# Narrow first and last tiles, with several steps packed into one PSUM use and one product slot

A Trainium2 kernel in raw Bass, reviewed for correctness before it was run.

## The reference

~~~python
import numpy as np
import jax
import jax.numpy as jnp
def _softmax(x, axis=-1):
    return jax.nn.softmax(x, axis=axis)
def _gelu(x):
    return jax.nn.gelu(x, approximate=True)
def _silu(x):
    return jax.nn.silu(x)
def _sigmoid(x):
    return jax.nn.sigmoid(x)
def _layernorm(x, axis=-1, eps=1e-05):
    m = jnp.mean(x, axis=axis, keepdims=True)
    v = jnp.var(x, axis=axis, keepdims=True)
    return (x - m) / jnp.sqrt(v + eps)
def _scatter_add(tgt, idx, src, axis=0):
    return tgt.at[idx].add(src)
def _segment_sum(src, seg, n):
    return jax.ops.segment_sum(src, seg, n)
kernel_name = 'mk_dlrm_tower_d1_rec_r8_a5f555'
def setup_inputs(seed: int=0):
    np.random.seed(seed)
    _w = jnp.asarray
    def _rec_inputs():
        import jax
        import jax.numpy as jnp
        _tk = jax.random.key(seed)
        dense_ctx = jax.random.normal(jax.random.fold_in(_tk, 190), (2048, 16), jnp.float32)
        ids = jnp.stack([jax.random.randint(jax.random.fold_in(_tk, 200 + f), (2048,), 0, v, jnp.int32) for f, v in enumerate([1000, 125000, 1250, 12500, 12500, 1250, 1000, 1000, 12500, 12500, 125000, 12500, 125000, 12500, 1250, 1000, 1250, 1250, 12500, 1000, 12500, 1000, 1000, 1000, 1000, 1000, 1250, 1250, 1000, 1000, 1000, 1000])], axis=1)
        tbl_0 = 0.05 * jax.random.normal(jax.random.fold_in(_tk, 500 + 0), (1000, 64), jnp.float32)
        tbl_1 = 0.05 * jax.random.normal(jax.random.fold_in(_tk, 500 + 1), (125000, 64), jnp.float32)
        tbl_2 = 0.05 * jax.random.normal(jax.random.fold_in(_tk, 500 + 2), (1250, 64), jnp.float32)
        tbl_3 = 0.05 * jax.random.normal(jax.random.fold_in(_tk, 500 + 3), (12500, 64), jnp.float32)
        tbl_4 = 0.05 * jax.random.normal(jax.random.fold_in(_tk, 500 + 4), (12500, 64), jnp.float32)
        tbl_5 = 0.05 * jax.random.normal(jax.random.fold_in(_tk, 500 + 5), (1250, 64), jnp.float32)
        tbl_6 = 0.05 * jax.random.normal(jax.random.fold_in(_tk, 500 + 6), (1000, 64), jnp.float32)
        tbl_7 = 0.05 * jax.random.normal(jax.random.fold_in(_tk, 500 + 7), (1000, 64), jnp.float32)
        tbl_8 = 0.05 * jax.random.normal(jax.random.fold_in(_tk, 500 + 8), (12500, 64), jnp.float32)
        tbl_9 = 0.05 * jax.random.normal(jax.random.fold_in(_tk, 500 + 9), (12500, 64), jnp.float32)
        tbl_10 = 0.05 * jax.random.normal(jax.random.fold_in(_tk, 500 + 10), (125000, 64), jnp.float32)
        tbl_11 = 0.05 * jax.random.normal(jax.random.fold_in(_tk, 500 + 11), (12500, 64), jnp.float32)
        tbl_12 = 0.05 * jax.random.normal(jax.random.fold_in(_tk, 500 + 12), (125000, 64), jnp.float32)
        tbl_13 = 0.05 * jax.random.normal(jax.random.fold_in(_tk, 500 + 13), (12500, 64), jnp.float32)
        tbl_14 = 0.05 * jax.random.normal(jax.random.fold_in(_tk, 500 + 14), (1250, 64), jnp.float32)
        tbl_15 = 0.05 * jax.random.normal(jax.random.fold_in(_tk, 500 + 15), (1000, 64), jnp.float32)
        tbl_16 = 0.05 * jax.random.normal(jax.random.fold_in(_tk, 500 + 16), (1250, 64), jnp.float32)
        tbl_17 = 0.05 * jax.random.normal(jax.random.fold_in(_tk, 500 + 17), (1250, 64), jnp.float32)
        tbl_18 = 0.05 * jax.random.normal(jax.random.fold_in(_tk, 500 + 18), (12500, 64), jnp.float32)
        tbl_19 = 0.05 * jax.random.normal(jax.random.fold_in(_tk, 500 + 19), (1000, 64), jnp.float32)
        tbl_20 = 0.05 * jax.random.normal(jax.random.fold_in(_tk, 500 + 20), (12500, 64), jnp.float32)
        tbl_21 = 0.05 * jax.random.normal(jax.random.fold_in(_tk, 500 + 21), (1000, 64), jnp.float32)
        tbl_22 = 0.05 * jax.random.normal(jax.random.fold_in(_tk, 500 + 22), (1000, 64), jnp.float32)
        tbl_23 = 0.05 * jax.random.normal(jax.random.fold_in(_tk, 500 + 23), (1000, 64), jnp.float32)
        tbl_24 = 0.05 * jax.random.normal(jax.random.fold_in(_tk, 500 + 24), (1000, 64), jnp.float32)
        tbl_25 = 0.05 * jax.random.normal(jax.random.fold_in(_tk, 500 + 25), (1000, 64), jnp.float32)
        tbl_26 = 0.05 * jax.random.normal(jax.random.fold_in(_tk, 500 + 26), (1250, 64), jnp.float32)
        tbl_27 = 0.05 * jax.random.normal(jax.random.fold_in(_tk, 500 + 27), (1250, 64), jnp.float32)
        tbl_28 = 0.05 * jax.random.normal(jax.random.fold_in(_tk, 500 + 28), (1000, 64), jnp.float32)
        tbl_29 = 0.05 * jax.random.normal(jax.random.fold_in(_tk, 500 + 29), (1000, 64), jnp.float32)
        tbl_30 = 0.05 * jax.random.normal(jax.random.fold_in(_tk, 500 + 30), (1000, 64), jnp.float32)
        tbl_31 = 0.05 * jax.random.normal(jax.random.fold_in(_tk, 500 + 31), (1000, 64), jnp.float32)
        _rk = jax.random.fold_in(_tk, 7)
        W_top1 = 0.0428746 * jax.random.normal(jax.random.fold_in(_tk, 801), (544, 512), jnp.float32)
        W_top2 = 0.0441942 * jax.random.normal(jax.random.fold_in(_tk, 802), (512, 256), jnp.float32)
        W_top3 = 0.0625 * jax.random.normal(jax.random.fold_in(_tk, 803), (256, 1), jnp.float32)
        b_top1 = jnp.zeros((512,), jnp.float32)
        b_top2 = jnp.zeros((256,), jnp.float32)
        return (dense_ctx, ids, tbl_0, tbl_1, tbl_2, tbl_3, tbl_4, tbl_5, tbl_6, tbl_7, tbl_8, tbl_9, tbl_10, tbl_11, tbl_12, tbl_13, tbl_14, tbl_15, tbl_16, tbl_17, tbl_18, tbl_19, tbl_20, tbl_21, tbl_22, tbl_23, tbl_24, tbl_25, tbl_26, tbl_27, tbl_28, tbl_29, tbl_30, tbl_31, W_top1, b_top1, W_top2, b_top2, W_top3)
    dense_ctx, ids, tbl_0, tbl_1, tbl_2, tbl_3, tbl_4, tbl_5, tbl_6, tbl_7, tbl_8, tbl_9, tbl_10, tbl_11, tbl_12, tbl_13, tbl_14, tbl_15, tbl_16, tbl_17, tbl_18, tbl_19, tbl_20, tbl_21, tbl_22, tbl_23, tbl_24, tbl_25, tbl_26, tbl_27, tbl_28, tbl_29, tbl_30, tbl_31, W_top1, b_top1, W_top2, b_top2, W_top3 = _rec_inputs()
    def _L0_rec_setup():
        import jax, jax.numpy as jnp
        import numpy as np
        B, F, D = (512, 32, 64)
        II, JJ = np.triu_indices(F, k=1)
        P = II.shape[0]
        key = jax.random.key(seed)
        kx, kk = jax.random.split(key)
        x = jax.random.normal(kx, (B, F, D), dtype=jnp.float32)
        kernels = jax.random.normal(kk, (P, D, D), dtype=jnp.float32) * 0.001
        return {'x': x, 'kernels': kernels}
    _L0_rec_all = _L0_rec_setup()
    _L0_rec_in = {k: v for k, v in _L0_rec_all.items() if k in ('kernels',)}
    del _L0_rec_all
    return {'dense_ctx': dense_ctx, 'ids': ids, 'tbl_0': tbl_0, 'tbl_1': tbl_1, 'tbl_2': tbl_2, 'tbl_3': tbl_3, 'tbl_4': tbl_4, 'tbl_5': tbl_5, 'tbl_6': tbl_6, 'tbl_7': tbl_7, 'tbl_8': tbl_8, 'tbl_9': tbl_9, 'tbl_10': tbl_10, 'tbl_11': tbl_11, 'tbl_12': tbl_12, 'tbl_13': tbl_13, 'tbl_14': tbl_14, 'tbl_15': tbl_15, 'tbl_16': tbl_16, 'tbl_17': tbl_17, 'tbl_18': tbl_18, 'tbl_19': tbl_19, 'tbl_20': tbl_20, 'tbl_21': tbl_21, 'tbl_22': tbl_22, 'tbl_23': tbl_23, 'tbl_24': tbl_24, 'tbl_25': tbl_25, 'tbl_26': tbl_26, 'tbl_27': tbl_27, 'tbl_28': tbl_28, 'tbl_29': tbl_29, 'tbl_30': tbl_30, 'tbl_31': tbl_31, 'W_top1': W_top1, 'b_top1': b_top1, 'W_top2': W_top2, 'b_top2': b_top2, 'W_top3': W_top3, 'L0_rec_kernels': _L0_rec_in['kernels']}
def reference(dense_ctx, ids, tbl_0, tbl_1, tbl_2, tbl_3, tbl_4, tbl_5, tbl_6, tbl_7, tbl_8, tbl_9, tbl_10, tbl_11, tbl_12, tbl_13, tbl_14, tbl_15, tbl_16, tbl_17, tbl_18, tbl_19, tbl_20, tbl_21, tbl_22, tbl_23, tbl_24, tbl_25, tbl_26, tbl_27, tbl_28, tbl_29, tbl_30, tbl_31, W_top1, b_top1, W_top2, b_top2, W_top3, L0_rec_kernels):
    import jax
    import jax.numpy as jnp
    def _L0_rec_ref(x, kernels):
        import jax, jax.numpy as jnp
        import numpy as np
        B, F, D = (512, 32, 64)
        II, JJ = np.triu_indices(F, k=1)
        P = II.shape[0]
        z = jnp.sum(x, axis=-1)
        xi = x[:, II, :]
        xj = x[:, JJ, :]
        outer = jnp.einsum('bpd,pde,bpe->bp', xi, kernels, xj)
        return jnp.concatenate([z, outer], axis=1)
    e = jnp.stack([tbl_0[ids[:, 0]], tbl_1[ids[:, 1]], tbl_2[ids[:, 2]], tbl_3[ids[:, 3]], tbl_4[ids[:, 4]], tbl_5[ids[:, 5]], tbl_6[ids[:, 6]], tbl_7[ids[:, 7]], tbl_8[ids[:, 8]], tbl_9[ids[:, 9]], tbl_10[ids[:, 10]], tbl_11[ids[:, 11]], tbl_12[ids[:, 12]], tbl_13[ids[:, 13]], tbl_14[ids[:, 14]], tbl_15[ids[:, 15]], tbl_16[ids[:, 16]], tbl_17[ids[:, 17]], tbl_18[ids[:, 18]], tbl_19[ids[:, 19]], tbl_20[ids[:, 20]], tbl_21[ids[:, 21]], tbl_22[ids[:, 22]], tbl_23[ids[:, 23]], tbl_24[ids[:, 24]], tbl_25[ids[:, 25]], tbl_26[ids[:, 26]], tbl_27[ids[:, 27]], tbl_28[ids[:, 28]], tbl_29[ids[:, 29]], tbl_30[ids[:, 30]], tbl_31[ids[:, 31]]], axis=1)
    z = _L0_rec_ref(e, L0_rec_kernels)
    z = z.reshape(z.shape[0], -1)
    h = jnp.concatenate([z, dense_ctx], axis=1)
    h = jnp.maximum(h @ W_top1 + b_top1, 0.0)
    h = jnp.maximum(h @ W_top2 + b_top2, 0.0)
    y = h @ W_top3
    return y
_drawn_inputs = setup_inputs
def setup_inputs(seed=0):
    import zlib
    import numpy as np
    out = dict(_drawn_inputs(seed))
    spreads = {'b_top1': (0.0, 0.1), 'b_top2': (0.0, 0.1)}
    factors = {'L0_rec_kernels': 64.0}
    for name, (base, spread) in spreads.items():
        noise = np.random.default_rng([zlib.crc32(name.encode()), seed]).standard_normal(out[name].shape)
        drawn = base * np.exp(spread * noise) if base else spread * noise
        out[name] = jnp.asarray(drawn.astype(out[name].dtype))
    for name, factor in factors.items():
        out[name] = (out[name] * factor).astype(out[name].dtype)
    return out
~~~

## The kernel before

This version passed the check below.

~~~python
import concourse.bass as bass
from concourse import mybir
from contextlib import ExitStack
P = 128
BATCH, FIELDS, DIM = 2048, 32, 64
DENSE = 16
N1, N2 = 512, 256
COUPLES = FIELDS // 2
TILE = 512
WIDTHS = [256, 256, 512, 512, 512]
TILES = len(WIDTHS)
GATHER_SLOTS = 8
XT_SLOTS = 20
FIRST_EXTRA = XT_SLOTS
EXTRAS = 4
Y_SLOTS = 3
GROUP = 4
PROD_SLOTS = 2 * GROUP
SETS = COUPLES // 4
QUADRANTS = 4
STRIPS = 16
J1, J2 = N1 // P, N2 // P
K_CHUNKS = [2, 4, 8, 8, 8, 8, 8, 8, 8, 8, 8, 8, 8, 8, 8, 8, 6]
def steps_of_tile():
    steps = []
    for k in range(COUPLES):
        if k == COUPLES - 1:
            steps += [("inner", SETS - 1, n) for n in range(3)]
        steps += [("pair", k, m) for m in range(k - k % 2)]
        if k % 4 == 0 and k:
            steps += [("inner", k // 4 - 1, n) for n in range(3)]
    return steps
def inner_units(s, n):
    a, b, c, d, e, f, g, h = range(8 * s, 8 * s + 8)
    return [((a, (c, d)), (h, (e, f))),
            ((c, (b, d)), (f, (e, g))),
            ((g, (e, h)), (b, (a, d)))][n]
def units_of(step):
    kind, k, m = step
    if kind == "pair":
        return (2 * k, (2 * m, 2 * m + 1)), (2 * k + 1, (2 * m, 2 * m + 1))
    return inner_units(k, m)
STEPS = steps_of_tile()
N_STEPS = len(STEPS)
N_GROUPS = N_STEPS // GROUP
UNITS = 2 * N_STEPS
CHUNKS = -(-N_STEPS // (2 * STRIPS))
GROUPS_PER_CHUNK = 2 * STRIPS // GROUP
PAIRS = FIELDS * (FIELDS - 1) // 2
assert sum(WIDTHS) == BATCH and N_STEPS % GROUP == 0 and 4 * UNITS // 2 >= PAIRS and sum(K_CHUNKS) == N_STEPS
def step_at(*step):
    return STEPS.index(step)
def k_chunk(d):
    c = 0
    while d >= sum(K_CHUNKS[:c + 1]):
        c += 1
    return c
def chunk_of(g):
    return g // GROUPS_PER_CHUNK
def ends_chunk(g):
    return g == N_GROUPS - 1 or chunk_of(g + 1) > chunk_of(g)
def unit_place(u):
    r = u % (QUADRANTS * STRIPS)
    return r % QUADRANTS, r // QUADRANTS
def last_step_of_couple(k):
    out = 0
    for d, (kind, a, b) in enumerate(STEPS):
        if kind == "pair" and k in (a, b) or kind == "inner" and a == k // 4:
            out = d
    return out
def first_step_of_couple(k):
    return min(d for d, (kind, a, _) in enumerate(STEPS) if kind == "pair" and a >= k)
def rowsets(t):
    return WIDTHS[t] // P
def first_block(t):
    return sum(WIDTHS[:t]) // P
AHEAD = 6
PAIR_STEPS = [8, 20, 36, 56, 72, 84, 100, 116]
MLP_STEPS = (4, 12, 20, 28)
def first_tile_work():
    work = {d: [] for d in range(N_STEPS)}
    for k in range(COUPLES):
        d = first_step_of_couple(k)
        work[d if k <= 8 else d - 3 if k < COUPLES - 1 else step_at("inner", SETS - 1, 0) - 9].append(("couple", 0, k))
    for s, d in enumerate((first_step_of_couple(4), step_at("inner", 1, 0) - 6, step_at("inner", 2, 0) - 8,
                           step_at("inner", SETS - 1, 0) - 7)):
        work[d].append(("extra", 0, s))
    for j in range(0, AHEAD, 2):
        work[N_STEPS - GROUP * (AHEAD - j) // 2].append(("couples", 1, j))
    work[N_STEPS - GROUP * (AHEAD // 2 + 1)].append(("fields", 0, 0))
    return work
def later_tile_work(t):
    work = {d: [] for d in range(N_STEPS)}
    for j, d in enumerate(PAIR_STEPS):
        n = COUPLES * t + AHEAD + 2 * j
        if n < COUPLES * TILES:
            work[d].append(("couples", *divmod(n, COUPLES)))
        if AHEAD + 2 * j == COUPLES - 2:
            work[d + GROUP].append(("fields", t, 0))
    for d, what in zip(MLP_STEPS, (("mlp1", t - 1, 0), ("mlp1", t - 1, 1), ("mlp2", t - 1, 0), ("mlp3", t - 1, 0))):
        work[d].append(what)
    work[2].append(("extra", t, 0))
    for s in range(1, SETS):
        work[step_at("inner", s - 1, 2) + 10].append(("extra", t, s))
    return work
def plan(t):
    work = first_tile_work() if t == 0 else later_tile_work(t)
    order = []
    for d in range(N_STEPS):
        order += work[d]
        order.append(("step", t, d))
        if d % GROUP == GROUP - 1:
            g = d // GROUP
            if g > 0:
                order.append(("sum", t, g - 1))
            elif t > 0:
                order.append(("sum", t - 1, N_GROUPS - 1))
    if t == TILES - 1:
        order.append(("sum", t, N_GROUPS - 1))
        order += [("mlp1", t, 0), ("mlp1", t, 1), ("mlp2", t, 0), ("mlp3", t, 0)]
    return order
PLAN = [what for t in range(TILES) for what in plan(t)]
Y_ORDER = [what for what in PLAN if what[0] not in ("sum", "extra")]
Y_USES = {what: u for u, what in enumerate(Y_ORDER)}
def y_use(*what):
    return Y_USES[what]
def copy_use(t, k):
    for what in (("couple", t, k), ("couples", t, k), ("couples", t, k - 1)):
        if what in Y_USES:
            return Y_USES[what]
def act_uses_through(u):
    return sum(what[0] != "step" for what in Y_ORDER[:u + 1])
def copied(t, k):
    return act_uses_through(copy_use(t, k))
GATHER_LEAD = 48
STEPS_BEFORE = {}
_steps = 0
for _what in PLAN:
    STEPS_BEFORE[_what] = _steps
    _steps += _what[0] == "step"
def steps_before_gather(t, k, i):
    what = Y_ORDER[copy_use(t, k)]
    count = 2 * rowsets(t)
    return STEPS_BEFORE[what] - GATHER_LEAD + (i + count * (k - what[2])) * 2 * TILE // P // count
def slot_of(t, k):
    return (COUPLES * t + k) % XT_SLOTS
def slots_of(t, step):
    kind, k, m = step
    if kind == "pair":
        return slot_of(t, m), slot_of(t, m)
    return [(slot_of(t, 4 * k + 1), slot_of(t, 4 * k + 2)),
            (FIRST_EXTRA, FIRST_EXTRA + 2), (FIRST_EXTRA + 1, FIRST_EXTRA + 3)][m]
def tower_program(nc, dense, ids, tables, pair_k, w1, w1z, b1, w2, b2, w3, out):
    f32, i32 = mybir.dt.float32, mybir.dt.int32
    ACT = mybir.ActivationFunctionType
    ALU = mybir.AluOpType
    with ExitStack() as ctx:
        def sb(name, shape, dt=f32):
            return ctx.enter_context(nc.sbuf_tensor(name, shape, dt))
        def bank(name, shape):
            return ctx.enter_context(nc.psum_tensor(name, shape, f32))
        def sem(name):
            return ctx.enter_context(nc.semaphore(name))
        kw = sb("kw", [P, N_STEPS, P])
        xt = sb("xt", [P, XT_SLOTS + EXTRAS, TILE])
        prod = sb("prod", [P, PROD_SLOTS, 2, TILE])
        rows = sb("rows", [P, GATHER_SLOTS, TILE // P, 2, DIM])
        h_in = sb("h_in", [P, CHUNKS, TILE])
        z_rows = sb("z_rows", [P, TILE // P, 2, DIM])
        z_in = sb("z_in", [P, TILE])
        h1 = sb("h1", [P, J1, TILE])
        h2 = sb("h2", [P, J2, TILE])
        w1_sb = sb("w1_sb", [P, CHUNKS, N1])
        w1z_sb = sb("w1z_sb", [P, N1])
        w2_sb = sb("w2_sb", [P, J1, N2])
        w3_sb = sb("w3_sb", [P, J2])
        b1_sb = sb("b1_sb", [P, J1])
        b2_sb = sb("b2_sb", [P, J2])
        ids_sb = sb("ids_sb", [P, BATCH // P, FIELDS], i32)
        ident = sb("ident", [P, P])
        spare = sb("spare", [P, 2 * P])
        ones_strip = sb("ones_strip", [P, 62])
        y_banks = [bank(f"y{i}", [P, 2, TILE]) for i in range(Y_SLOTS)]
        accs = [bank(f"acc{i}", [P, TILE]) for i in range(2)]
        ids_loaded = sem("ids_loaded")
        ident_zeroed = sem("ident_zeroed")
        strip_zeroed = sem("strip_zeroed")
        consts_made = sem("consts_made")
        z_rows_zeroed = sem("z_rows_zeroed")
        k_loaded = [sem(f"k_loaded{c}") for c in range(len(K_CHUNKS))]
        gathered = [sem(f"gathered{s}") for s in range(GATHER_SLOTS)]
        extra_made = sem("extra_made")
        y_full = sem("y_full")
        y_read = sem("y_read")
        act_read = sem("act_read")
        summed = sem("summed")
        acc_read = sem("acc_read")
        paused = sem("paused")
        fields_summed = sem("fields_summed")
        fields_doubled = sem("fields_doubled")
        dense_loaded = sem("dense_loaded")
        small_loaded = sem("small_loaded")
        weights_loaded = sem("weights_loaded")
        out_stored = sem("out_stored")
        block = ctx.enter_context(nc.Block())
        def couple(t, k):
            return COUPLES * t + k
        def rows_in(n):
            return sum(16 * 2 * rowsets(m // COUPLES) for m in range(n % GATHER_SLOTS, n + 1, GATHER_SLOTS))
        @block.gpsimd
        def _(pool):
            pool.memset(ident[:], 0.0).then_inc(ident_zeroed, 1)
            pool.wait_ge(ident_zeroed, 1)
            pool.affine_select(out=ident[:], in_=ident[:], compare_op=ALU.not_equal, fill=1.0, base=0,
                               pattern=[[-1, P]], channel_multiplier=1).then_inc(consts_made, 1)
            pool.wait_ge(ids_loaded, 16)
            for t in range(TILES):
                for k in range(COUPLES):
                    n = couple(t, k)
                    s = n % GATHER_SLOTS
                    if n >= GATHER_SLOTS:
                        pool.wait_ge(y_full, copy_use(*divmod(n - GATHER_SLOTS, COUPLES)) + 1)
                        pool.wait_ge(fields_summed, n - GATHER_SLOTS + 1)
                    for h in range(2):
                        for c in range(rowsets(t)):
                            f = 2 * k + h
                            b = first_block(t) + c
                            if t > 0:
                                pool.wait_ge(y_read, steps_before_gather(t, k, rowsets(t) * h + c))
                            else:
                                pauses = 2 * rowsets(t) * k + rowsets(t) * h + c
                                if pauses > 0:
                                    pool.wait_ge(paused, pauses)
                                pool.memset(spare[:], 0.0).then_inc(paused, 1)
                            pool.indirect_dma_start(
                                out=rows[:, s, c, h, :], out_offset=None, in_=tables[f],
                                in_offset=bass.IndirectOffsetOnAxis(ap=ids_sb[:, b, f:f + 1], axis=0)
                            ).then_inc(gathered[s], 16)
            for s in range(GATHER_SLOTS):
                pool.wait_ge(gathered[s], rows_in(COUPLES * TILES - GATHER_SLOTS + s))
        @block.sync
        def _(sp):
            sp.dma_start(ids_sb[:], ids).then_inc(ids_loaded, 16)
            first = 0
            for c, n in enumerate(K_CHUNKS):
                sp.dma_start(kw[:, first:first + n, :],
                             pair_k[:, first * P:(first + n) * P].rearrange("p (k e) -> p k e", e=P)
                             ).then_inc(k_loaded[c], 16)
                first += n
            sp.dma_start(b1_sb[:], b1).then_inc(small_loaded, 16)
            sp.dma_start(b2_sb[:], b2).then_inc(small_loaded, 16)
            sp.dma_start(w3_sb[:], w3).then_inc(small_loaded, 16)
            sp.dma_start(w1_sb[:], w1).then_inc(weights_loaded, 16)
            sp.dma_start(w1z_sb[:], w1z).then_inc(weights_loaded, 16)
            sp.dma_start(w2_sb[:], w2).then_inc(weights_loaded, 16)
            sp.wait_ge(z_rows_zeroed, 1)
            for t in range(TILES):
                if t > 0:
                    sp.wait_ge(y_full, y_use("fields", t - 1, 0) + 1)
                for half in range(2):
                    sp.dma_start(z_rows[:, 0:rowsets(t), half, FIELDS:FIELDS + DENSE],
                                 dense[:, first_block(t):first_block(t) + rowsets(t), :]).then_inc(dense_loaded, 16)
        @block.scalar
        def _(act):
            def copy_couples(t, k, count):
                u = copy_use(t, k)
                w = WIDTHS[t]
                act.wait_ge(y_full, u + 1)
                if couple(t, k) >= XT_SLOTS:
                    before, kb = divmod(couple(t, k) + count - 1 - XT_SLOTS, COUPLES)
                    act.wait_ge(y_read, N_STEPS * before + last_step_of_couple(kb) + 1)
                s = slot_of(t, k)
                nc.scalar.copy(xt[:, s:s + count, 0:w], y_banks[u % Y_SLOTS][:, 0:count, 0:w]).then_inc(act_read, 1)
            def make_extra(t, s):
                b, d, e = [slot_of(t, 4 * s + n) for n in range(3)]
                g = slot_of(t, 4 * s + 3)
                act.wait_ge(act_read, copied(t, 4 * s + 3))
                if s > 0:
                    act.wait_ge(y_read, N_STEPS * t + step_at("inner", s - 1, 2) + 1)
                elif t > 0:
                    act.wait_ge(y_read, N_STEPS * (t - 1) + step_at("inner", SETS - 1, 2) + 1)
                x0, x1, x2, x3 = range(FIRST_EXTRA, FIRST_EXTRA + EXTRAS)
                w = WIDTHS[t]
                nc.scalar.copy(xt[0:DIM, x0, 0:w], xt[DIM:P, b, 0:w]).then_inc(extra_made, 1)
                nc.scalar.copy(xt[0:DIM, x3, 0:w], xt[0:DIM, b, 0:w]).then_inc(extra_made, 1)
                nc.scalar.copy(xt[DIM:P, x0:x3 + 1:3, 0:w], xt[DIM:P, d:d + 1, 0:w].to_broadcast([DIM, 2, w])
                               ).then_inc(extra_made, 1)
                nc.scalar.copy(xt[0:DIM, x1:x2 + 1, 0:w], xt[0:DIM, e:e + 1, 0:w].to_broadcast([DIM, 2, w])
                               ).then_inc(extra_made, 1)
                nc.scalar.copy(xt[DIM:P, x2, 0:w], xt[0:DIM, g, 0:w]).then_inc(extra_made, 1)
                nc.scalar.copy(xt[DIM:P, x1, 0:w], xt[DIM:P, g, 0:w]).then_inc(extra_made, 1)
            def read_acc(t, c):
                act.wait_ge(summed, N_GROUPS * t + min(GROUPS_PER_CHUNK * (c + 1), N_GROUPS))
                if t > 0:
                    act.wait_ge(y_full, y_use("mlp1", t - 1, 1) + 1)
                w = WIDTHS[t]
                nc.scalar.copy(h_in[:, c, 0:w], accs[(CHUNKS * t + c) % 2][:, 0:w]).then_inc(acc_read, 1)
            def read_fields(t):
                u = y_use("fields", t, 0)
                w = WIDTHS[t]
                act.wait_ge(y_full, u + 1)
                nc.scalar.copy(z_in[:, 0:w], y_banks[u % Y_SLOTS][:, 0, 0:w]).then_inc(act_read, 1)
            def read_mlp1(t, pair):
                u = y_use("mlp1", t, pair)
                w = WIDTHS[t]
                if t == 0 and pair == 0:
                    act.wait_ge(small_loaded, 48)
                elif pair == 0:
                    act.wait_ge(y_full, y_use("mlp2", t - 1, 0) + 1)
                    act.wait_ge(out_stored, 16 * t)
                act.wait_ge(y_full, u + 1)
                for h in range(2):
                    j = 2 * pair + h
                    last = nc.scalar.activation(h1[:, j, 0:w], y_banks[u % Y_SLOTS][:, h, 0:w], ACT.Relu,
                                                bias=b1_sb[:, j:j + 1])
                last.then_inc(act_read, 1)
            def read_mlp2(t):
                u = y_use("mlp2", t, 0)
                w = WIDTHS[t]
                if t > 0:
                    act.wait_ge(y_full, y_use("mlp3", t - 1, 0) + 1)
                act.wait_ge(y_full, u + 1)
                for j in range(J2):
                    last = nc.scalar.activation(h2[:, j, 0:w], y_banks[u % Y_SLOTS][:, j, 0:w], ACT.Relu,
                                                bias=b2_sb[:, j:j + 1])
                last.then_inc(act_read, 1)
            def read_mlp3(t):
                u = y_use("mlp3", t, 0)
                w = WIDTHS[t]
                act.wait_ge(y_full, u + 1)
                nc.scalar.copy(h1[0:1, 0, 0:w], y_banks[u % Y_SLOTS][0:1, 0, 0:w]).then_inc(act_read, 1)
                act.wait_ge(act_read, act_uses_through(u))
                act.dma_start(out[0:1, P * first_block(t):P * first_block(t) + w], h1[0:1, 0, 0:w]
                              ).then_inc(out_stored, 16)
            for what, t, n in PLAN:
                if what == "couple":
                    copy_couples(t, n, 1)
                elif what == "couples":
                    copy_couples(t, n, 2)
                elif what == "extra":
                    make_extra(t, n)
                elif what == "sum" and ends_chunk(n):
                    read_acc(t, chunk_of(n))
                elif what == "fields":
                    read_fields(t)
                elif what == "mlp1":
                    read_mlp1(t, n)
                elif what == "mlp2":
                    read_mlp2(t)
                elif what == "mlp3":
                    read_mlp3(t)
            act.wait_ge(out_stored, 16 * TILES)
        @block.vector
        def _(dve):
            dve.memset(ones_strip[:], 0.0).then_inc(strip_zeroed, 1)
            dve.memset(z_rows[:], 0.0).then_inc(z_rows_zeroed, 1)
            dve.wait_ge(strip_zeroed, 1)
            dve.memset(ones_strip[0:DIM, 30:31], 1.0).then_inc(consts_made, 1)
            dve.memset(ones_strip[DIM:P, 31:32], 1.0).then_inc(consts_made, 1)
            dve.wait_ge(z_rows_zeroed, 1)
            def field_sums(t, k):
                n = couple(t, k)
                dve.wait_ge(gathered[n % GATHER_SLOTS], rows_in(n))
                if k == 0 and t > 0:
                    dve.wait_ge(y_full, y_use("fields", t - 1, 0) + 1)
                nc.vector.reduce_sum(z_rows[:, 0:rowsets(t), 0, 2 * k:2 * k + 2],
                                     rows[:, n % GATHER_SLOTS, 0:rowsets(t), :, :], axis=mybir.AxisListType.X
                                     ).then_inc(fields_summed, 1)
                if k == COUPLES - 1:
                    dve.wait_ge(fields_summed, n + 1)
                    nc.vector.tensor_copy(z_rows[:, 0:rowsets(t), 1, 0:FIELDS], z_rows[:, 0:rowsets(t), 0, 0:FIELDS]
                                          ).then_inc(fields_doubled, 1)
            def multiply(t, d):
                n = N_STEPS * t + d
                g = N_GROUPS * t + d // GROUP
                u = y_use("step", t, d)
                w = WIDTHS[t]
                dve.wait_ge(y_full, u + 1)
                if g >= 2 and d % GROUP == 0:
                    dve.wait_ge(summed, g - 1)
                if STEPS[d][0] == "inner" and STEPS[d][2] > 0:
                    dve.wait_ge(extra_made, 6 * (SETS * t + STEPS[d][1] + 1))
                m0, m1 = slots_of(t, STEPS[d])
                if m0 == m1:
                    x = xt[:, m0:m0 + 1, 0:w].to_broadcast([P, 2, w])
                elif m0 < m1:
                    x = xt[:, m0:m1 + 1:m1 - m0, 0:w]
                nc.vector.tensor_tensor(prod[:, n % PROD_SLOTS, :, 0:w], y_banks[u % Y_SLOTS][:, :, 0:w], x, ALU.mult
                                        ).then_inc(y_read, 1)
            for what, t, n in PLAN:
                if what == "couple":
                    field_sums(t, n)
                elif what == "couples":
                    field_sums(t, n)
                    field_sums(t, n + 1)
                elif what == "step":
                    multiply(t, n)
        @block.tensor
        def _(pe):
            def take_y(u):
                if u >= Y_SLOTS:
                    kind, t, d = Y_ORDER[u - Y_SLOTS]
                    if kind == "step":
                        pe.wait_ge(y_read, N_STEPS * t + d + 1)
                    else:
                        pe.wait_ge(act_read, act_uses_through(u - Y_SLOTS))
                return y_banks[u % Y_SLOTS]
            def transpose_couples(t, k, count):
                y = None
                for h in range(count):
                    n = couple(t, k + h)
                    s = n % GATHER_SLOTS
                    pe.wait_ge(gathered[s], rows_in(n))
                    if h == 0:
                        y = take_y(copy_use(t, k))
                    for c in range(rowsets(t)):
                        last = nc.tensor.transpose(y[:, h, P * c:P * c + P],
                                                   rows[:, s, c, :, :].rearrange("p h d -> p (h d)"), ident[:])
                last.then_inc(y_full, 1)
            def do_step(t, d):
                units = units_of(STEPS[d])
                pe.wait_ge(act_read, copied(t, max(units[0][0], units[1][0]) // 2))
                if t == 0 and (d == 0 or k_chunk(d) != k_chunk(d - 1)):
                    pe.wait_ge(k_loaded[k_chunk(d)], 16)
                y = take_y(y_use("step", t, d))
                w = WIDTHS[t]
                for h in range(2):
                    part = slice(DIM * h, DIM * h + DIM)
                    last = nc.tensor.matmul(y[:, h, 0:w], kw[part, d, :], xt[part, slot_of(t, units[h][0] // 2), 0:w],
                                            start=True, stop=True)
                last.then_inc(y_full, 1)
            def sum_group(t, g):
                c = CHUNKS * t + chunk_of(g)
                acc = accs[c % 2]
                w = WIDTHS[t]
                if (g == 0 or chunk_of(g - 1) != chunk_of(g)) and c >= 2:
                    pe.wait_ge(acc_read, c - 1)
                pe.wait_ge(y_read, N_STEPS * t + GROUP * (g + 1))
                for i in range(2 * GROUP):
                    u = 2 * GROUP * g + i
                    q, s = unit_place(u)
                    last = nc.tensor.matmul(acc[32 * q:32 * q + 32, 0:w], ones_strip[:, 30 - 2 * s:62 - 2 * s],
                                            prod[:, (N_STEPS * t + u // 2) % PROD_SLOTS, u % 2, 0:w],
                                            start=s == 0, stop=ends_chunk(g) and i >= 2 * GROUP - QUADRANTS)
                last.then_inc(summed, 1)
            def transpose_fields(t):
                pe.wait_ge(fields_doubled, t + 1)
                pe.wait_ge(dense_loaded, 32 * (t + 1))
                y = take_y(y_use("fields", t, 0))
                for c in range(rowsets(t)):
                    last = nc.tensor.transpose(y[:, 0, P * c:P * c + P],
                                               z_rows[:, c, :, :].rearrange("p h d -> p (h d)"), ident[:])
                last.then_inc(y_full, 1)
            def mlp1(t, pair):
                if pair == 0:
                    if t == 0:
                        pe.wait_ge(weights_loaded, 48)
                    pe.wait_ge(acc_read, CHUNKS * (t + 1))
                    pe.wait_ge(act_read, act_uses_through(y_use("fields", t, 0)))
                w = WIDTHS[t]
                y = take_y(y_use("mlp1", t, pair))
                for h in range(2):
                    j = 2 * pair + h
                    for c in range(CHUNKS):
                        nc.tensor.matmul(y[:, h, 0:w], w1_sb[:, c, j * P:(j + 1) * P], h_in[:, c, 0:w],
                                         start=c == 0, stop=False)
                for h in range(2):
                    part = slice(DIM * h, DIM * h + DIM)
                    j = 2 * pair + h
                    last = nc.tensor.matmul(y[:, h, 0:w], w1z_sb[part, j * P:(j + 1) * P], z_in[part, 0:w],
                                            start=False, stop=True)
                last.then_inc(y_full, 1)
            def mlp2(t):
                pe.wait_ge(act_read, act_uses_through(y_use("mlp1", t, 1)))
                y = take_y(y_use("mlp2", t, 0))
                w = WIDTHS[t]
                for j in range(J2):
                    for c in range(J1):
                        last = nc.tensor.matmul(y[:, j, 0:w], w2_sb[:, c, j * P:(j + 1) * P], h1[:, c, 0:w],
                                                start=c == 0, stop=c == J1 - 1)
                last.then_inc(y_full, 1)
            def mlp3(t):
                pe.wait_ge(act_read, act_uses_through(y_use("mlp2", t, 0)))
                y = take_y(y_use("mlp3", t, 0))
                w = WIDTHS[t]
                for c in range(J2):
                    last = nc.tensor.matmul(y[0:1, 0, 0:w], w3_sb[:, c:c + 1], h2[:, c, 0:w],
                                            start=c == 0, stop=c == J2 - 1)
                last.then_inc(y_full, 1)
            pe.wait_ge(consts_made, 3)
            for what, t, n in PLAN:
                if what == "couple":
                    transpose_couples(t, n, 1)
                elif what == "couples":
                    transpose_couples(t, n, 2)
                elif what == "step":
                    do_step(t, n)
                elif what == "sum":
                    sum_group(t, n)
                elif what == "fields":
                    transpose_fields(t)
                elif what == "mlp1":
                    mlp1(t, n)
                elif what == "mlp2":
                    mlp2(t)
                elif what == "mlp3":
                    mlp3(t)
def kernel(**inputs):
    import numpy as np
    import concourse.bacc as bacc
    from concourse.bass_utils import run_bass_kernel_spmd
    f32 = mybir.dt.float32
    nc = bacc.Bacc("TRN2", target_bir_lowering=False, num_devices=1)
    arrays = {}
    def dram_in(name, a):
        a = np.ascontiguousarray(a)
        arrays[name] = a
        return nc.dram_tensor(name, a.shape, mybir.dt.from_np(a.dtype), kind="ExternalInput").ap()
    ids = np.asarray(inputs["ids"]).reshape(BATCH // P, P, FIELDS).transpose(1, 0, 2)
    dense = np.asarray(inputs["dense_ctx"]).reshape(BATCH // P, P, DENSE).transpose(1, 0, 2)
    index = {}
    for i in range(FIELDS):
        for j in range(i + 1, FIELDS):
            index[(i, j)] = len(index)
    pair_k = np.asarray(inputs["L0_rec_kernels"])
    w_top1 = np.asarray(inputs["W_top1"])
    k = np.zeros((P, N_STEPS, P), pair_k.dtype)
    w1 = np.zeros((CHUNKS, P, N1), w_top1.dtype)
    for d, step in enumerate(STEPS):
        for h, (i, targets) in enumerate(units_of(step)):
            u = 2 * d + h
            q, s = unit_place(u)
            for n, f in enumerate(targets):
                pair = index[(min(i, f), max(i, f))]
                k[DIM * h:DIM * h + DIM, d, DIM * n:DIM * n + DIM] = pair_k[pair] if i < f else pair_k[pair].T
                w1[u // (QUADRANTS * STRIPS), 32 * q + 2 * s + n] = w_top1[FIELDS + pair]
    w1z = np.zeros((P, N1), w_top1.dtype)
    for half in (0, DIM):
        w1z[half:half + FIELDS] = w_top1[:FIELDS]
        w1z[half + FIELDS:half + FIELDS + DENSE] = w_top1[FIELDS + PAIRS:]
    args = [
        dram_in("dense", dense),
        dram_in("ids", ids),
        [dram_in(f"tbl_{f}", np.asarray(inputs[f"tbl_{f}"])) for f in range(FIELDS)],
        dram_in("pair_k", k.reshape(P, N_STEPS * P)),
        dram_in("w1", w1.transpose(1, 0, 2)),
        dram_in("w1z", w1z),
        dram_in("b1", np.asarray(inputs["b_top1"]).reshape(J1, P).T),
        dram_in("w2", np.asarray(inputs["W_top2"]).reshape(J1, P, N2).transpose(1, 0, 2)),
        dram_in("b2", np.asarray(inputs["b_top2"]).reshape(J2, P).T),
        dram_in("w3", np.asarray(inputs["W_top3"]).reshape(J2, P).T),
        nc.dram_tensor("out", (1, BATCH), f32, kind="ExternalOutput").ap(),
    ]
    tower_program(nc, *args)
    r = run_bass_kernel_spmd(nc, [arrays], core_ids=[0])
    return r.results[0]["out"].reshape(BATCH, 1)
~~~

## The change

The batch is split into six tiles of widths 128, 256, 512, 512, 512 and 128, so that the first tile can start after fewer gathers and the last one leaves a shorter tail. A narrow tile packs 4 or 2 steps side by side into one Y use and one `prod` slot, so that `y_full` traffic and PSUM rotation are paid once per full-width use. Groups of summed steps become 16, 8 or 4 steps long accordingly. Gather pacing is now counted in full-width step equivalents.

~~~diff
--- before.py
+++ after.py
@@ -6,17 +6,17 @@
 DENSE = 16
 N1, N2 = 512, 256
 COUPLES = FIELDS // 2
 TILE = 512
-WIDTHS = [256, 256, 512, 512, 512]
+WIDTHS = [128, 256, 512, 512, 512, 128]
 TILES = len(WIDTHS)
 GATHER_SLOTS = 8
 XT_SLOTS = 20
 FIRST_EXTRA = XT_SLOTS
 EXTRAS = 4
 Y_SLOTS = 3
-GROUP = 4
-PROD_SLOTS = 2 * GROUP
+GROUP_SLOTS = 4
+PROD_SLOTS = 2 * GROUP_SLOTS
 SETS = COUPLES // 4
 QUADRANTS = 4
 STRIPS = 16
 J1, J2 = N1 // P, N2 // P
@@ -41,25 +41,32 @@
         return (2 * k, (2 * m, 2 * m + 1)), (2 * k + 1, (2 * m, 2 * m + 1))
     return inner_units(k, m)
 STEPS = steps_of_tile()
 N_STEPS = len(STEPS)
-N_GROUPS = N_STEPS // GROUP
 UNITS = 2 * N_STEPS
 CHUNKS = -(-N_STEPS // (2 * STRIPS))
-GROUPS_PER_CHUNK = 2 * STRIPS // GROUP
+CHUNK_STEPS = 2 * STRIPS
 PAIRS = FIELDS * (FIELDS - 1) // 2
-assert sum(WIDTHS) == BATCH and N_STEPS % GROUP == 0 and 4 * UNITS // 2 >= PAIRS and sum(K_CHUNKS) == N_STEPS
+assert sum(WIDTHS) == BATCH and 4 * UNITS // 2 >= PAIRS and sum(K_CHUNKS) == N_STEPS
 def step_at(*step):
     return STEPS.index(step)
 def k_chunk(d):
     c = 0
     while d >= sum(K_CHUNKS[:c + 1]):
         c += 1
     return c
-def chunk_of(g):
-    return g // GROUPS_PER_CHUNK
-def ends_chunk(g):
-    return g == N_GROUPS - 1 or chunk_of(g + 1) > chunk_of(g)
+def pack(t):
+    return TILE // WIDTHS[t]
+def groups(t):
+    size = GROUP_SLOTS * pack(t)
+    return list(range(0, N_STEPS, size)) + [N_STEPS]
+def group_number(t, d):
+    return sum(len(groups(before)) - 1 for before in range(t)) + d // (GROUP_SLOTS * pack(t))
+def ends_chunk(t, g):
+    end = groups(t)[g + 1]
+    return end == N_STEPS or end % CHUNK_STEPS == 0
+assert all(P % pack(t) == 0 and N_STEPS % pack(t) == 0 and CHUNK_STEPS % (GROUP_SLOTS * pack(t)) == 0
+           for t in range(TILES))
 def unit_place(u):
     r = u % (QUADRANTS * STRIPS)
     return r % QUADRANTS, r // QUADRANTS
 def last_step_of_couple(k):
@@ -75,56 +82,60 @@
 def first_block(t):
     return sum(WIDTHS[:t]) // P
 AHEAD = 6
 PAIR_STEPS = [8, 20, 36, 56, 72, 84, 100, 116]
+PAUSED_TILES = 1
 MLP_STEPS = (4, 12, 20, 28)
 def first_tile_work():
     work = {d: [] for d in range(N_STEPS)}
+    p = pack(0)
     for k in range(COUPLES):
         d = first_step_of_couple(k)
-        work[d if k <= 8 else d - 3 if k < COUPLES - 1 else step_at("inner", SETS - 1, 0) - 9].append(("couple", 0, k))
+        d = d if k <= 8 else d - 3 if k < COUPLES - 1 else step_at("inner", SETS - 1, 0) - 9
+        work[d // p * p].append(("couple", 0, k))
     for s, d in enumerate((first_step_of_couple(4), step_at("inner", 1, 0) - 6, step_at("inner", 2, 0) - 8,
                            step_at("inner", SETS - 1, 0) - 7)):
-        work[d].append(("extra", 0, s))
+        work[d // p * p].append(("extra", 0, s))
     for j in range(0, AHEAD, 2):
-        work[N_STEPS - GROUP * (AHEAD - j) // 2].append(("couples", 1, j))
-    work[N_STEPS - GROUP * (AHEAD // 2 + 1)].append(("fields", 0, 0))
+        work[N_STEPS - 2 * (AHEAD - j)].append(("couples", 1, j))
+    work[N_STEPS - 2 * AHEAD - 4].append(("fields", 0, 0))
     return work
 def later_tile_work(t):
     work = {d: [] for d in range(N_STEPS)}
+    p = pack(t)
     for j, d in enumerate(PAIR_STEPS):
         n = COUPLES * t + AHEAD + 2 * j
         if n < COUPLES * TILES:
-            work[d].append(("couples", *divmod(n, COUPLES)))
+            work[d // p * p].append(("couples", *divmod(n, COUPLES)))
         if AHEAD + 2 * j == COUPLES - 2:
-            work[d + GROUP].append(("fields", t, 0))
+            work[d // p * p + 4].append(("fields", t, 0))
     for d, what in zip(MLP_STEPS, (("mlp1", t - 1, 0), ("mlp1", t - 1, 1), ("mlp2", t - 1, 0), ("mlp3", t - 1, 0))):
         work[d].append(what)
-    work[2].append(("extra", t, 0))
+    work[0].append(("extra", t, 0))
     for s in range(1, SETS):
-        work[step_at("inner", s - 1, 2) + 10].append(("extra", t, s))
+        work[(step_at("inner", s - 1, 2) + 10) // p * p].append(("extra", t, s))
     return work
 def plan(t):
     work = first_tile_work() if t == 0 else later_tile_work(t)
     order = []
     for d in range(N_STEPS):
         order += work[d]
         order.append(("step", t, d))
-        if d % GROUP == GROUP - 1:
-            g = d // GROUP
+        if d + 1 in groups(t):
+            g = groups(t).index(d + 1) - 1
             if g > 0:
                 order.append(("sum", t, g - 1))
             elif t > 0:
-                order.append(("sum", t - 1, N_GROUPS - 1))
+                order.append(("sum", t - 1, len(groups(t - 1)) - 2))
     if t == TILES - 1:
-        order.append(("sum", t, N_GROUPS - 1))
+        order.append(("sum", t, len(groups(t)) - 2))
         order += [("mlp1", t, 0), ("mlp1", t, 1), ("mlp2", t, 0), ("mlp3", t, 0)]
     return order
 PLAN = [what for t in range(TILES) for what in plan(t)]
-Y_ORDER = [what for what in PLAN if what[0] not in ("sum", "extra")]
+Y_ORDER = [what for what in PLAN if what[0] not in ("sum", "extra") and (what[0] != "step" or what[2] % pack(what[1]) == 0)]
 Y_USES = {what: u for u, what in enumerate(Y_ORDER)}
-def y_use(*what):
-    return Y_USES[what]
+def y_use(kind, t, n):
+    return Y_USES[(kind, t, n // pack(t) * pack(t) if kind == "step" else n)]
 def copy_use(t, k):
     for what in (("couple", t, k), ("couples", t, k), ("couples", t, k - 1)):
         if what in Y_USES:
             return Y_USES[what]
@@ -137,12 +148,16 @@
 _steps = 0
 for _what in PLAN:
     STEPS_BEFORE[_what] = _steps
     _steps += _what[0] == "step"
+FULL_STEPS = [0]
+for _t in range(TILES):
+    for _d in range(N_STEPS):
+        FULL_STEPS.append(FULL_STEPS[-1] + WIDTHS[_t] / TILE)
 def steps_before_gather(t, k, i):
     what = Y_ORDER[copy_use(t, k)]
-    count = 2 * rowsets(t)
-    return STEPS_BEFORE[what] - GATHER_LEAD + (i + count * (k - what[2])) * 2 * TILE // P // count
+    goal = FULL_STEPS[STEPS_BEFORE[what]] - GATHER_LEAD + i + 2 * rowsets(t) * (k - what[2])
+    return sum(done <= goal for done in FULL_STEPS) - 1 if goal > 0 else 0
 def slot_of(t, k):
     return (COUPLES * t + k) % XT_SLOTS
 def slots_of(t, step):
     kind, k, m = step
@@ -162,9 +177,9 @@
         def sem(name):
             return ctx.enter_context(nc.semaphore(name))
         kw = sb("kw", [P, N_STEPS, P])
         xt = sb("xt", [P, XT_SLOTS + EXTRAS, TILE])
-        prod = sb("prod", [P, PROD_SLOTS, 2, TILE])
+        prod = sb("prod", [P, PROD_SLOTS, 2 * TILE])
         rows = sb("rows", [P, GATHER_SLOTS, TILE // P, 2, DIM])
         h_in = sb("h_in", [P, CHUNKS, TILE])
         z_rows = sb("z_rows", [P, TILE // P, 2, DIM])
         z_in = sb("z_in", [P, TILE])
@@ -202,8 +217,16 @@
         small_loaded = sem("small_loaded")
         weights_loaded = sem("weights_loaded")
         out_stored = sem("out_stored")
         block = ctx.enter_context(nc.Block())
+        def y_part(t, d):
+            u, w, i = y_use("step", t, d), WIDTHS[t], d % pack(t)
+            return y_banks[u % Y_SLOTS][:, :, i * w:i * w + w]
+        def prod_part(t, d):
+            w, i = WIDTHS[t], d % (GROUP_SLOTS * pack(t))
+            slot = GROUP_SLOTS * (group_number(t, d) % 2) + i // pack(t)
+            first = i % pack(t) * 2 * w
+            return prod[:, slot, first:first + 2 * w].rearrange("p (h b) -> p h b", h=2)
         def couple(t, k):
             return COUPLES * t + k
         def rows_in(n):
             return sum(16 * 2 * rowsets(m // COUPLES) for m in range(n % GATHER_SLOTS, n + 1, GATHER_SLOTS))
@@ -224,11 +247,12 @@
                     for h in range(2):
                         for c in range(rowsets(t)):
                             f = 2 * k + h
                             b = first_block(t) + c
-                            if t > 0:
-                                pool.wait_ge(y_read, steps_before_gather(t, k, rowsets(t) * h + c))
-                            else:
+                            steps = steps_before_gather(t, k, rowsets(t) * h + c) if t > 0 else 0
+                            if steps > 0:
+                                pool.wait_ge(y_read, steps)
+                            elif t < PAUSED_TILES:
                                 pauses = 2 * rowsets(t) * k + rowsets(t) * h + c
                                 if pauses > 0:
                                     pool.wait_ge(paused, pauses)
                                 pool.memset(spare[:], 0.0).then_inc(paused, 1)
@@ -289,9 +313,9 @@
                                ).then_inc(extra_made, 1)
                 nc.scalar.copy(xt[DIM:P, x2, 0:w], xt[0:DIM, g, 0:w]).then_inc(extra_made, 1)
                 nc.scalar.copy(xt[DIM:P, x1, 0:w], xt[DIM:P, g, 0:w]).then_inc(extra_made, 1)
             def read_acc(t, c):
-                act.wait_ge(summed, N_GROUPS * t + min(GROUPS_PER_CHUNK * (c + 1), N_GROUPS))
+                act.wait_ge(summed, group_number(t, min(CHUNK_STEPS * (c + 1), N_STEPS) - 1) + 1)
                 if t > 0:
                     act.wait_ge(y_full, y_use("mlp1", t - 1, 1) + 1)
                 w = WIDTHS[t]
                 nc.scalar.copy(h_in[:, c, 0:w], accs[(CHUNKS * t + c) % 2][:, 0:w]).then_inc(acc_read, 1)
@@ -338,10 +362,10 @@
                 elif what == "couples":
                     copy_couples(t, n, 2)
                 elif what == "extra":
                     make_extra(t, n)
-                elif what == "sum" and ends_chunk(n):
-                    read_acc(t, chunk_of(n))
+                elif what == "sum" and ends_chunk(t, n):
+                    read_acc(t, groups(t)[n] // CHUNK_STEPS)
                 elif what == "fields":
                     read_fields(t)
                 elif what == "mlp1":
                     read_mlp1(t, n)
@@ -370,24 +394,22 @@
                     dve.wait_ge(fields_summed, n + 1)
                     nc.vector.tensor_copy(z_rows[:, 0:rowsets(t), 1, 0:FIELDS], z_rows[:, 0:rowsets(t), 0, 0:FIELDS]
                                           ).then_inc(fields_doubled, 1)
             def multiply(t, d):
-                n = N_STEPS * t + d
-                g = N_GROUPS * t + d // GROUP
-                u = y_use("step", t, d)
-                w = WIDTHS[t]
-                dve.wait_ge(y_full, u + 1)
-                if g >= 2 and d % GROUP == 0:
+                g = group_number(t, d)
+                w = WIDTHS[t]
+                if d % pack(t) == 0:
+                    dve.wait_ge(y_full, y_use("step", t, d) + 1)
+                if g >= 2 and d in groups(t):
                     dve.wait_ge(summed, g - 1)
                 if STEPS[d][0] == "inner" and STEPS[d][2] > 0:
                     dve.wait_ge(extra_made, 6 * (SETS * t + STEPS[d][1] + 1))
                 m0, m1 = slots_of(t, STEPS[d])
                 if m0 == m1:
                     x = xt[:, m0:m0 + 1, 0:w].to_broadcast([P, 2, w])
                 elif m0 < m1:
                     x = xt[:, m0:m1 + 1:m1 - m0, 0:w]
-                nc.vector.tensor_tensor(prod[:, n % PROD_SLOTS, :, 0:w], y_banks[u % Y_SLOTS][:, :, 0:w], x, ALU.mult
-                                        ).then_inc(y_read, 1)
+                nc.vector.tensor_tensor(prod_part(t, d), y_part(t, d), x, ALU.mult).then_inc(y_read, 1)
             for what, t, n in PLAN:
                 if what == "couple":
                     field_sums(t, n)
                 elif what == "couples":
@@ -400,9 +422,9 @@
             def take_y(u):
                 if u >= Y_SLOTS:
                     kind, t, d = Y_ORDER[u - Y_SLOTS]
                     if kind == "step":
-                        pe.wait_ge(y_read, N_STEPS * t + d + 1)
+                        pe.wait_ge(y_read, N_STEPS * t + d + pack(t))
                     else:
                         pe.wait_ge(act_read, act_uses_through(u - Y_SLOTS))
                 return y_banks[u % Y_SLOTS]
             def transpose_couples(t, k, count):
@@ -421,28 +443,31 @@
                 units = units_of(STEPS[d])
                 pe.wait_ge(act_read, copied(t, max(units[0][0], units[1][0]) // 2))
                 if t == 0 and (d == 0 or k_chunk(d) != k_chunk(d - 1)):
                     pe.wait_ge(k_loaded[k_chunk(d)], 16)
-                y = take_y(y_use("step", t, d))
+                if d % pack(t) == 0:
+                    take_y(y_use("step", t, d))
+                y = y_part(t, d)
                 w = WIDTHS[t]
                 for h in range(2):
                     part = slice(DIM * h, DIM * h + DIM)
-                    last = nc.tensor.matmul(y[:, h, 0:w], kw[part, d, :], xt[part, slot_of(t, units[h][0] // 2), 0:w],
+                    last = nc.tensor.matmul(y[:, h, :], kw[part, d, :], xt[part, slot_of(t, units[h][0] // 2), 0:w],
                                             start=True, stop=True)
-                last.then_inc(y_full, 1)
+                if d % pack(t) == pack(t) - 1:
+                    last.then_inc(y_full, 1)
             def sum_group(t, g):
-                c = CHUNKS * t + chunk_of(g)
+                first, end = groups(t)[g:g + 2]
+                c = CHUNKS * t + first // CHUNK_STEPS
                 acc = accs[c % 2]
                 w = WIDTHS[t]
-                if (g == 0 or chunk_of(g - 1) != chunk_of(g)) and c >= 2:
+                if first % CHUNK_STEPS == 0 and c >= 2:
                     pe.wait_ge(acc_read, c - 1)
-                pe.wait_ge(y_read, N_STEPS * t + GROUP * (g + 1))
-                for i in range(2 * GROUP):
-                    u = 2 * GROUP * g + i
+                pe.wait_ge(y_read, N_STEPS * t + end)
+                for u in range(2 * first, 2 * end):
                     q, s = unit_place(u)
                     last = nc.tensor.matmul(acc[32 * q:32 * q + 32, 0:w], ones_strip[:, 30 - 2 * s:62 - 2 * s],
-                                            prod[:, (N_STEPS * t + u // 2) % PROD_SLOTS, u % 2, 0:w],
-                                            start=s == 0, stop=ends_chunk(g) and i >= 2 * GROUP - QUADRANTS)
+                                            prod_part(t, u // 2)[:, u % 2, :],
+                                            start=s == 0, stop=ends_chunk(t, g) and u >= 2 * end - QUADRANTS)
                 last.then_inc(summed, 1)
             def transpose_fields(t):
                 pe.wait_ge(fields_doubled, t + 1)
                 pe.wait_ge(dense_loaded, 32 * (t + 1))
~~~

## The check

The check is the build for the chip, then a run in the instruction-level simulator with its race detector on. The run must end, and the outputs must be finite and agree with the reference within bounds. The ways it can end:

A. it passes
B. a data race: two accesses to the same memory (SBUF, PSUM or DRAM) that nothing orders, a PSUM bank conflict among them
C. a semaphore race: a wait that different increments can meet, or an increment or clear that is not ordered with a wait and can change what the wait sees
D. deadlock or hang: instructions wait on each other for ever, whether the build finds the cycle, the simulator stops, or the run times out
E. NaN or inf turns up in an output or on the way
F. wrong values: finite, but they differ from the reference by more than the check allows
G. a read of memory that was never written or still holds another tile's data, or an access out of bounds
H. the build refuses the kernel: no space, an operand or instruction that the hardware rules do not allow, or a check of the builder such as low-precision accumulation
I. the chip stops the program with an error

## The review, before the run

`STEPS` has 124 entries and `CHUNKS` is 4. `pack` is 4, 2, 1, 1, 1, 4 for tiles 0 to 5. Group sizes are 16, 8, 4, 4, 4, 16, which gives 8, 16, 31, 31, 31 and 8 groups. The module asserts hold.

**Order of the plan at tile boundaries (least trusted).** The last sum of tile t-1 is emitted when the first group of tile t closes: `if d + 1 in groups(t)` with g = 0 appends `("sum", t - 1, len(groups(t - 1)) - 2)`. Before the change every group had 4 steps, so this sum followed step 3 and preceded the work at step 4. `MLP_STEPS = (4, 12, 20, 28)` has not changed.

For t = 1, `groups(1)` is 0, 8, 16 and so on, so `("sum", 0, 7)` comes after step 7. `("mlp1", 0, 0)` still sits in `work[4]`, ahead of it.

The engines then do the following:
- The tensor engine reaches `mlp1(0, 0)` after step (1, 3) and executes `pe.wait_ge(acc_read, CHUNKS * (t + 1))`, which asks for 4.
- In tile 0 `ends_chunk` is true for g = 1, 3, 5 and 7. The scalar engine has copied chunks 0 to 2 after sums 1, 3 and 5, so `acc_read` is 3.
- The fourth increment is `read_acc(0, 3)`. It waits for `summed` to reach `group_number(0, 123) + 1` = 8.
- `summed` is 7. The eighth increment is `sum_group(0, 7)`, which lies later in the tensor engine's own stream.
- The scalar engine meets `read_mlp1(0, 0)` before `read_acc(0, 3)` and waits on `y_full`, which the tensor engine cannot raise.
- The vector engine stops at step (1, 4) for the same `y_full`, and the gathers stop behind it.

No other instruction increments `summed` or `acc_read`, so nothing breaks the cycle. Tile 5 repeats the fault: `("sum", 4, 30)` follows step 15, while both `mlp1` parts of tile 4 stand at steps 4 and 12. Tiles 2 to 4 are ordered correctly, since their first group ends after step 3.

**Could something fail sooner, in tile 0?**
- Y uses: a pack counts as one use at its first step and raises `y_full` at its last, so no other Y use may fall inside it. Couples, `fields` and MLP work all land on multiples of the pack. Safe.
- Y reuse: `take_y` waits `N_STEPS * t + d + pack(t)`, so all parts are read before the bank is written again. `y_full` comes only after all four steps' matmuls, so the tensor and vector engines do not meet in a bank.
- PSUM bits: each part is a single `start=True, stop=True` matmul. According to the Trainium skill's PSUM page, a starting matmul clears the written bits of the bank and leaves data alone, so neighbouring parts survive.
- `prod`: slots alternate by `group_number(t, d) % 2`. A group start waits for `summed` of g - 1, which covers the group two back. Four slots of 1024 floats hold 16 packed steps of 256.
- Sums: `sum_group` waits `N_STEPS * t + end`. Chunk starts fall on multiples of 32, where `s == 0` opens all four quadrants.
- Couples: each is copied at or before the start of the pack that first uses it. Couple 5 is needed in pack 8–11 and copied at 8; couple 12 is needed in pack 64–67 and copied at 60.
- Extras: sets go in at 4, 28, 68 and 100, after couples 3, 7, 11 and 15 and after the previous inner steps.
- `xt` reuse: couples (1, 4) and (1, 5) at step 120 wait for `y_read` 112, already issued in packs up to 108–111.
- Gathers: rows are still guarded by `y_full` and `fields_summed`. A paced wait lies below the step of its own copy, because the lead of 48 exceeds the largest offset, 15.
- `paused` counts 2k + h with one row set, which matches its increments.
- Shapes, slices of access patterns and SBUF size raise no objection; `prod` keeps its size.

Tile 0 therefore runs cleanly, and the program stops early in tile 1.

Chances: A 2%, B 1%, C 1%, D 93%, E 0.5%, F 1%, G 0.5%, H 0.5%, I 0.5%.

Forecast: D.

## The result

The version deadlocked.

~~~text
DeadlockException: Deadlock detected!
simulate(): machine quiescent with 14 timeline(s) still parked — deadlock:
  core 0 I-2314: parked on SemWait { wait: SyncWait { sync_type: semaphore, id: 131, ant_name: Some("y_full"), wait_mode: sem_ge_imm, wait_value: Some(99), wait_reg: None }, receive_overhead_ns: 0 }
  core 0 I-2415: parked on SemWait { wait: SyncWait { sync_type: semaphore, id: 131, ant_name: Some("y_full"), wait_mode: sem_ge_imm, wait_value: Some(54), wait_reg: None }, receive_overhead_ns: 8 }
  core 0 I-2416: parked on DeviceAcquire { device: Engine { engine: Activation, component: WAIT_STAGE }, role: OTHER, parts: DeviceParts { mask: 65535, mode: 0 } }
  core 0 I-2418: parked on DeviceAcquire { device: Engine { engine: Activation, component: WAIT_STAGE }, role: OTHER, parts: DeviceParts { mask: 65535, mode: 0 } }
  core 0 I-2420: parked on DeviceAcquire { device: Engine { engine: Activation, component: WAIT_STAGE }, role: OTHER, parts: DeviceParts { mask: 65535, mode: 0 } }
  core 0 I-3075: parked on SemWait { wait: SyncWait { sync_type: semaphore, id: 131, ant_name: Some("y_full"), wait_mode: sem_ge_imm, wait_value: Some(55), wait_reg: None }, receive_overhead_ns: 7 }
  core 0 I-3076: parked on DeviceAcquire { device: Engine { engine: DVE, component: WAIT_STAGE }, role: OTHER, parts: DeviceParts { mask: 65535, mode: 0 } }
  core 0 I-3078: parked on DeviceAcquire { device: Engine { engine: DVE, component: WAIT_STAGE }, role: OTHER, parts: DeviceParts { mask: 65535, mode: 0 } }
  core 0 I-3079: parked on DeviceAcquire { device: Engine { engine: DVE, component: WAIT_STAGE }, role: OTHER, parts: DeviceParts { mask: 65535, mode: 0 } }
  core 0 I-3081: parked on DeviceAcquire { device: Engine { engine: DVE, component: WAIT_STAGE }, role: OTHER, parts: DeviceParts { mask: 65535, mode: 0 } }
  core 0 I-3083: parked on DeviceAcquire { device: Engine { engine: DVE, component: WAIT_STAGE }, role: OTHER, parts: DeviceParts { mask: 65535, mode: 0 } }
  core 0 I-3085: parked on DeviceAcquire { device: Engine { engine: DVE, component: WAIT_STAGE }, role: OTHER, parts: DeviceParts { mask: 65535, mode: 0 } }
  core 0 I-447: parked on SemWait { wait: SyncWait { sync_type: semaphore, id: 131, ant_name: Some("y_full"), wait_mode: sem_ge_imm, wait_value: Some(57), wait_reg: None }, receive_overhead_ns: 8 }
  core 0 I-5214: parked on SemWait { wait: SyncWait { sync_type: semaphore, id: 135, ant_name: Some("acc_read"), wait_mode: sem_ge_imm, wait_value: Some(4), wait_reg: None }, receive_overhead_ns: 12 }
  Core 0: PE waits for ACT, ACT waits for PE.
[cut]
~~~

## The repair

A later version passed the same check. Against the failing version:

~~~diff
--- before.py
+++ after.py
@@ -84,7 +84,7 @@
 AHEAD = 6
 PAIR_STEPS = [8, 20, 36, 56, 72, 84, 100, 116]
 PAUSED_TILES = 1
-MLP_STEPS = (4, 12, 20, 28)
+MLP_STEPS = (0, 8, 16, 24)
 def first_tile_work():
     work = {d: [] for d in range(N_STEPS)}
     p = pack(0)
@@ -109,7 +109,7 @@
         if AHEAD + 2 * j == COUPLES - 2:
             work[d // p * p + 4].append(("fields", t, 0))
     for d, what in zip(MLP_STEPS, (("mlp1", t - 1, 0), ("mlp1", t - 1, 1), ("mlp2", t - 1, 0), ("mlp3", t - 1, 0))):
-        work[d].append(what)
+        work[groups(t)[1] + d].append(what)
     work[0].append(("extra", t, 0))
     for s in range(1, SETS):
         work[(step_at("inner", s - 1, 2) + 10) // p * p].append(("extra", t, s))
~~~

## Which parts matter

Each of these was run through the same check:

- only the part of the repair at lines 87 to 87 (from `MLP_STEPS = (4, 12, 20, 28)`) of the failing version: deadlocked, as before
- only the part of the repair at lines 112 to 112 (from `work[d].append(what)`) of the failing version: passed the check

## Why

The fault is an order in the plan. For t = 1 and t = 5, `mlp1` of tile t-1 is emitted before the last sum of tile t-1, which it needs.

`plan(t)` emits that sum when the first group of tile t closes. It tests `if d + 1 in groups(t)` and, with g = 0, appends `("sum", t - 1, len(groups(t - 1)) - 2)`. Groups now hold `GROUP_SLOTS * pack(t)` steps, the last one of a tile possibly fewer. For t = 1, `pack` is 2, so the first group is steps 0 to 7 and `("sum", 0, 7)` follows step (1, 7). `MLP_STEPS = (4, 12, 20, 28)` and `work[d].append(what)` still place `("mlp1", 0, 0)` ahead of step (1, 4). Before the change every group had four steps, so the sum followed step 3 and came first.

In code order the two engines of the cycle stand as follows:

- **Tensor engine**, after step (1, 3): `mlp1(0, 0)` runs `pe.wait_ge(acc_read, CHUNKS * (t + 1))`, a wait for 4. Its `sum_group(0, 7)` lies later.
- **Scalar engine**: `read_mlp1(0, 0)` comes before `read_acc(0, 3)`. The first waits for `y_full`, which `mlp1(0, 0)` would raise. The second would raise `acc_read` from 3 to 4, but only after `summed` reaches 8, and the eighth increment is `sum_group(0, 7)`.

So the tensor engine waits for `read_acc(0, 3)`. That sits behind a scalar wait only the tensor engine can end. It also needs a sum further down the tensor engine's own stream.

The numbers agree with the message. Tile 0 has 16 couples, 31 packs, one `fields` and three `couples`, which is 51 Y uses. Tile 1 adds packs 0–1 and 2–3 as uses 51 and 52.

- `mlp1(0, 0)` is use 53, so the scalar engine waits for `y_full` 54.
- Step (1, 4) is use 54, so the vector engine waits for 55.
- Pack 6–7 is use 55 and `("couples", 1, 6)` is use 56. The gathers of couple (1, 14) wait for it with 57.
- `("fields", 1, 0)`, placed at step 76, comes after 51 uses, 38 packs, four MLP uses and five `couples`. It is use 98, and the sync engine waits for 99 before tile 2's dense loads.

The last three waits are followers. The cycle is the tool's "PE waits for ACT, ACT waits for PE."

The line that cures it is `work[groups(t)[1] + d].append(what)`; alone it passed the check. `groups(t)[1]` is the step right after the first group, and `plan` emits that group's trailing sum before `work[groups(t)[1]]`. No offset of zero or more can then precede the sum. With the old offsets `mlp1` starts at step 12 in tile 1, 8 in tiles 2 to 4, and 20 in tile 5. The fix removes the cycle and does not merely quiet the checker.

`MLP_STEPS = (0, 8, 16, 24)` is not needed for the cure. Alone it deadlocked, since `mlp1` then stands at step 0, ahead of the sum in every later tile. Together with the other line it puts the MLP parts of tiles 2 to 4 back at 4, 12, 20 and 28.

By the code, tile 5 held the same fault: its first group ends after step 15 and `mlp1` stood at 4 and 12. The failing run never got that far, so this is not run. The effect of the two placements on time is not shown.

## On a chip

A chip would very likely hang as well, because the waits form a cycle in the engines' own instruction streams, whatever the timing. This rests on the code and on the Trainium skill's page "Debugging Trainium Hangs", which lists an unsatisfiable set of semaphore waits among the usual causes; no chip run is shown.

## The review in hindsight

The review was right, and its forecast matches the message for each engine it names; it did not mention the sync engine, which is a follower. The deciding step was to treat the plan as each engine's program order and to ask where the last sum of the earlier tile now lands: "`("sum", 0, 7)` comes after step 7. `("mlp1", 0, 0)` still sits in `work[4]`, ahead of it." It then put values on the wait: 4 wanted, 3 reached, with the fourth behind `summed` = 8.

It also stated that the scalar engine meets `read_mlp1(0, 0)` before `read_acc(0, 3)`, which gives the two-engine cycle the tool names. Its claim that tile 0 runs cleanly fits the message, where every engine in the cycle is parked at the start of tile 1.

No real flaw shows. Two phrases are loose. "No other instruction increments `summed` or `acc_read`" is true of the instructions the engines can still reach; later sums and copies increment them too. And the vector engine stops "for the same `y_full`". It is the same semaphore, but the value is 55, one use past the 54 on which the scalar engine stands.

## What to carry to other kernels

When a group size becomes variable, look for every fixed step number that was correct only because of the old size. Here `MLP_STEPS` silently relied on the first group ending after step 3. Where one plan list is the program order of several engines, check that each producer stands before its consumer in it for every tile kind, especially where work of one tile is carried into the next. Anchor such offsets to the computed boundary: here the anchored line alone passed, and the new constants alone, which are offsets meant for that line, deadlocked.
